# A change to a kernel

A Trainium2 kernel in Tile for eight cores. Each change is traced through the code before it is run; then its result is given, and at the end why.

## The inputs

From the reference program:

~~~python
kernel_name = 'mk_macaron_d2_jaxref_r8_ed6a13'
~~~

The reference program's inputs, by name, type and shape, before any split over the cores:

~~~text
L0_attn_x: bfloat16 [4, 256, 256]
L0_attn_Wq: bfloat16 [2048, 256]
L0_attn_Wk: bfloat16 [512, 256]
L0_attn_Wv: bfloat16 [512, 256]
L0_attn_Wo: bfloat16 [256, 2048]
L0_ffn_w_gate_up: bfloat16 [2048, 256]
L0_ffn_w_down: bfloat16 [256, 1024]
L1_attn_W_qkv: bfloat16 [768, 256]
L1_attn_W_o: bfloat16 [256, 256]
L1_ffn_gate_w: bfloat16 [8, 256]
L1_ffn_w_gate: bfloat16 [8, 256, 176]
L1_ffn_w_up: bfloat16 [8, 256, 176]
L1_ffn_w_down: bfloat16 [8, 176, 256]
L1_ffn_sw_gate: bfloat16 [256, 704]
L1_ffn_sw_up: bfloat16 [256, 704]
L1_ffn_sw_down: bfloat16 [704, 256]
L1_ffn_shared_gate_w: bfloat16 [256, 1]
~~~

## The kernel

This version passes the check below. Lines that stand in the diff are not repeated here, as marked.

~~~python
import numpy as np
import ml_dtypes
from concourse import bass, mybir
from concourse.libnrt import PhysicalAddress
from concourse.replica_groups import get_dma_mask_from_physical, logical_to_physical_core_id
F32 = mybir.dt.float32
BF = mybir.dt.bfloat16
FH = mybir.dt.float16
FR = mybir.dt.float32r
ALU = mybir.AluOpType
ACT = mybir.ActivationFunctionType
AX = mybir.AxisListType
NEG = -1.0e30
TOK = ("core_a", "core_b")
# ... lines 15 to 27 stand in the diff
    inv0 = 1.0 / 10000.0 ** (np.arange(0, 128, 2, dtype=np.float32) / 128)
    inv1 = 1.0 / 10000.0 ** (np.arange(0, 16, 2, dtype=np.float32) / 16)
    ident = np.eye(128, dtype=np.float32)
    perm0 = np.zeros((128, 128), np.float32)
    for m in range(128):
        if m < 64:
            perm0[m + 64, m] = -1.0
        else:
            perm0[m - 64, m] = 1.0
    perm1 = np.zeros((128, 128), np.float32)
    for m in range(128):
        if m % 2 == 0:
            perm1[m + 1, m] = -1.0
        else:
            perm1[m - 1, m] = 1.0
    rowm = np.zeros((128, 8), np.float32)
    for p in range(128):
        rowm[p, p // 16] = 1.0
    i = np.arange(128)[:, None]
    j = np.arange(128)[None, :]
    tri = np.where(j <= i, 0.0, NEG).astype(np.float32)
    zero = np.zeros((128, 128), np.float32)
    halves = []
    tabs = []
    for half in range(2):
        pos = np.arange(128, dtype=np.float32) + 128 * half
        f0 = np.repeat(inv0, 2)[:, None] * pos[None, :]
        f1 = np.tile(np.repeat(inv1, 2), 8)[:, None] * pos[None, :]
        m0 = tri if half == 0 else zero
# ... lines 57 to 63 stand in the diff
    statf = np.concatenate([ident, perm0, np.ones((128, 128), np.float32)], axis=1).astype(np.float32)
    return masks, tabs, stat, statf, rowm
def _peer(arm, r):
    lg = arm.logical - arm.logical % 8 + r
    ph = logical_to_physical_core_id(lg, 0, trn_type="TRN2")
    return PhysicalAddress.from_phys(ph), get_dma_mask_from_physical(arm.pa.phys, ph)
def kernel(tc, ins, outs):
    nc = tc.nc
    out = outs[0]
    POOL = mybir.EngineType.Pool
    mask_np, tab_np, stat_np, statf_np, rowm_np = _tables()
    mask_d = nc.inline_tensor(mask_np, name="mask_tab")
    tab_d = nc.inline_tensor(tab_np, name="rope_tab")
    statf_d = nc.inline_tensor(statf_np, name="statf_tab")
    stat_d = nc.inline_tensor(stat_np, name="stat_tab")
    rowm_d = nc.inline_tensor(rowm_np, name="rowm_tab")
    with (
        tc.tile_pool(name="const", bufs=1) as cp,
        tc.tile_pool(name="wts", bufs=1) as wp,
        tc.tile_pool(name="work", bufs=2) as sp,
        tc.tile_pool(name="small", bufs=4) as mp,
# ... lines 85 to 98 stand in the diff
        tabs = cp.tile([128, 4 * 128], F32, name="tabs")
        rowm = cp.tile([128, 8], F32, name="rowm")
        nGU = wp.tile([128, 8, 256], BF, name="nGU")
        nD = wp.tile([128, 2, 512], BF, name="nD")
        nQ = wp.tile([128, 8, 256], BF, name="nQ")
        nK = wp.tile([128, 2, 256], BF, name="nK")
        nV = wp.tile([128, 2, 256], BF, name="nV")
        nO = wp.tile([128, 2, 1024], BF, name="nO")
# ... lines 107 to 154 stand in the diff
        tab1 = tabs[:, 256:512].rearrange("p (a t) -> p a t", a=2)
        mask0 = masks[:, 0:128]
# ... lines 157 to 173 stand in the diff
            if copy_flip[0]:
                nc.vector.tensor_copy(dst, src)
            else:
                nc.scalar.copy(dst, src)
        def transpose_into(dst, blocks):
            ps = psB("tps", BF)
            for i, b in enumerate(blocks):
                nc.tensor.transpose(ps[:, i * 128:(i + 1) * 128], b, identb[:])
# ... lines 182 to 218 stand in the diff
                                   [nO[:, b, hd * 128:(hd + 1) * 128] for hd in range(4 * q, 4 * q + 4) for b in range(2)])
# ... lines 220 to 242 stand in the diff
                for i, t in enumerate(srcs):
                    for k in range(2):
                        nc.tensor.transpose(ps[:, (2 * i + k) * 128:(2 * i + k + 1) * 128],
                                            t[:, k * 128:(k + 1) * 128], ident)
                n = 2 * len(srcs)
# ... lines 248 to 290 stand in the diff
                ps = psB("rb")
                nc.tensor.matmul(ps[:, 0:128], lhsT=ones, rhs=D[:], start=True, stop=True)
# ... lines 293 to 460 stand in the diff
                L = mp.tile([128, 9], F32, name="L")
                nc.vector.tensor_scalar(L[:], pr[:, 0:9], r[:], None, ALU.mult)
                m8 = mp.tile([128, 8], F32, name="m8")
                nc.vector.max(m8[:], L[:, 0:8])
                nb = mp.tile([128, 1], F32, name="nb")
                nc.vector.tensor_scalar(nb[:], m8[:, 0:1], m8[:, 1:2], -0.5, ALU.add, ALU.mult)
                th = mp.tile([128, 9], F32, name="th")
                nc.scalar.activation(th[:, 0:8], L[:, 0:8], ACT.Tanh, bias=nb[:])
                nc.scalar.activation(th[:, 8:9], L[:, 8:9], ACT.Tanh, scale=0.5)
                qr = mp.tile([128, 1], F32, name="qr")
                nc.vector.tensor_scalar(qr[:], r[:], 0.25, None, ALU.mult)
                cw = mp.tile([128, 9], F32, name="cw")
                nc.vector.tensor_scalar(cw[:], th[:], 1.0, qr[:], ALU.add, ALU.mult)
                nc.vector.scalar_tensor_tensor(cw[:, 0:8], L[:, 0:8], m8[:, 1:2], cw[:, 0:8], ALU.is_ge, ALU.mult)
                h = sp.tile([128, 2112], FH, name="hmoe", bufs=1)
                hT = sp.tile([128, 17, 128], FH, name="hmT", bufs=1)
                ps_o = psC("mo")
                done = [0]
                def down(upto):
                    n0, n1 = done[0], (17 if upto == 2112 else upto // 128)
                    while n0 < n1:
                        n = min(8, n1 - n0)
                        ps = psB("hT", FH)
                        full = 0
                        for i in range(n):
                            c = n0 + i
                            w = 64 if c == 16 else 128
                            nc.tensor.transpose(ps[0:w, i * 128:(i + 1) * 128], h[:, c * 128:c * 128 + w], ident)
                            full += w == 128
                        if full:
                            evac(hT[:, n0:n0 + full, :].rearrange("p c t -> p (c t)"), ps[:, 0:full * 128])
                        if full < n:
                            evac(hT[0:64, 16, :], ps[0:64, full * 128:(full + 1) * 128])
                        for i in range(n):
                            c = n0 + i
                            w = 64 if c == 16 else 128
                            nc.tensor.matmul(ps_o[:, 0:256], lhsT=hT[0:w, c, :], rhs=wD[0:w, c, :],
                                             start=(c == 0), stop=(c == 16))
# ... lines 499 to 536 stand in the diff
                cc.remote_dma(fin[:, me, :], x6[:], remote_sem=cc.sems[5], pid=pa.pnc, routing_id=pa.rid, dma_engine_mask=mk)
                if me == 0:
                    cc.wait_inc(cc.sems[5], 96, acquire=[fin[:]])
            nc.sync.dma_start(out=out.rearrange("b (h p) f -> p (b h) f", p=128), in_=fin[:])
~~~

## The check

Each version is built for the chip and then run in the instruction-level simulator with its race detector on. The run must end, and the outputs must be finite and agree with the reference within bounds. A version can fail by a data race, a semaphore race, a deadlock, NaN or inf, wrong values, a read of memory that it has not written, or a refusal by the build. The simulator fills memory that was never written with NaN and refuses most reads of bytes that still belong to an earlier tile. Tile gives a tile its slot at its first write; tiles of one tag take their slots in the order in which the code first writes them, while other ready work may be reordered; a deadlock over slots is found when the kernel is built. The race detector takes semaphore waits and drains, with what follows from them, as order. Queue order serves between TensorE's matmuls and transposes, except in the row-tile case below; on another engine it does not order a compute instruction's write after an earlier compute instruction's read, whatever the distance. It also counts as data races, when nothing orders them, two engines on one PSUM bank and 32-partition quadrant, reads included; two matmuls from different row tiles of one tiling mode into one bank and quadrant; and two Pool instructions in which different Q7 cores both read or both write the same 16 partitions, the cores being counted from each operand's start partition. A wait on an engine's compute instruction covers its earlier compute instructions. Most reads of SBUF or PSUM bytes last written under another tensor's name are refused, padding included.

## Change 1, to the kernel above

~~~diff
--- before.py
+++ after.py
@@ -15,13 +15,11 @@
 def input_shard_spec():
     return {
         "L0_attn_x": (TOK, "hbm", None),
-        "L0_ffn_w_gate_up": ("hbm", None),
         "L0_ffn_w_down": (None, "hbm"),
         "L0_attn_Wq": ("hbm", None),
         "L0_attn_Wk": ("hbm", None),
         "L0_attn_Wv": ("hbm", None),
         "L0_attn_Wo": (None, "hbm"),
-        "L1_attn_W_qkv": ("hbm", None),
         "L1_attn_W_o": (None, "hbm"),
     }
 def _tables():
@@ -57,7 +55,8 @@
         m1 = np.full((128, 128), NEG, np.float32) if half == 0 else zero
         halves.append(np.concatenate(
             [m0, tri, m1], axis=1))
-        tabs.append(np.concatenate([np.cos(f0), np.sin(f0), np.cos(f1), np.sin(f1)], axis=1))
+        sp0 = np.roll(np.sin(f0), 64, axis=0)
+        tabs.append(np.concatenate([np.cos(f0), sp0, np.cos(f1), np.sin(f1)], axis=1))
     masks = np.concatenate(halves).astype(ml_dtypes.bfloat16)
     tabs = np.concatenate(tabs).astype(np.float32)
     stat = np.concatenate([ident, perm1], axis=1).astype(np.float16)
@@ -85,14 +84,14 @@
         tc.tile_pool(name="ps", bufs=1, space=bass.MemoryType.PSUM) as pp,
     ):
         def psA(name="A"):
-            return pp.tile([128, 1024], F32, name=name, tag="A", bufs=2)
+            return pp.tile([128, 512], F32, name=name, tag="A", bufs=4)
         def psB(name="B", dt=F32):
             return pp.tile([128, 512 if dt == F32 else 1024], dt, name=name, tag="B", bufs=3)
         def psC(name="C"):
             return pp.tile([128, 512], F32, name=name, tag="C", bufs=1)
         stat = cp.tile([128, 256], FH, name="stat")
         statf = cp.tile([128, 384], F32, name="statf")
-        permr = cp.tile([128, 128], FR, name="permr")
+        permr = cp.tile([128, 256], FR, name="permr")
         identb = cp.tile([128, 128], BF, name="identb")
         xin = cp.tile([128, 256], BF, name="xin")
         masks = cp.tile([128, 3 * 128], BF, name="masks")
@@ -107,48 +106,52 @@
         nQKV1 = wp.tile([128, 3, 256], BF, name="nQKV1")
         nO1 = wp.tile([128, 2, 128], BF, name="nO1")
         nGW = wp.tile([8, 256], BF, name="nGW")
+        nc.sync.dma_start(out=xin[:], in_=ins["L0_attn_x"][0])
+        ha = nc.scalar.partition_id() % 2
         nc.sync.dma_start(out=stat[:], in_=stat_d[:, :])
-        nc.scalar.dma_start(out=xin[:], in_=ins["L0_attn_x"][0])
-        gu = ins["L0_ffn_w_gate_up"].rearrange("(b p) h -> p b h", p=128)
-        nc.sync.dma_start(out=nGU[:, 0:4], in_=gu[:, 0:4])
-        nc.scalar.dma_start(out=nGU[:, 4:8], in_=gu[:, 4:8])
+        gu = ins["L0_ffn_w_gate_up"]
+        for q in range(2):
+            nc.scalar.dma_start(out=nGU[:, 4 * q:4 * q + 4],
+                                in_=gu[bass.ds(ha * 512 + 1024 * q, 512), :].rearrange("(b p) h -> p b h", p=128))
         nc.sync.dma_start(out=nD[:], in_=ins["L0_ffn_w_down"].rearrange("(b p) i -> p b i", p=128))
-        wq = ins["L0_attn_Wq"].rearrange("(b p) h -> p b h", p=128)
-        nc.sync.dma_start(out=nK[:], in_=ins["L0_attn_Wk"].rearrange("(b p) h -> p b h", p=128))
-        nc.sync.dma_start(out=nV[:], in_=ins["L0_attn_Wv"].rearrange("(b p) h -> p b h", p=128))
-        nc.sync.dma_start(out=nQ[:], in_=wq)
         half = nc.sync.partition_id() % 2
-        nc.sync.dma_start(out=tabs[:], in_=tab_d[bass.ds(half * 128, 128), :])
-        nc.sync.dma_start(out=masks[:], in_=mask_d[bass.ds(half * 128, 128), :])
-        nc.sync.dma_start(out=statf[:], in_=statf_d[:, :])
-        nc.gpsimd.tensor_copy(permr[:], statf[:, 128:256])
-        nc.gpsimd.tensor_copy(identb[:], stat[:, 0:128])
-        nc.sync.dma_start(out=nO[:], in_=ins["L0_attn_Wo"].rearrange("(b p) i -> p b i", p=128))
-        nc.sync.dma_start(out=nQKV1[:], in_=ins["L1_attn_W_qkv"].rearrange("(b p) h -> p b h", p=128))
-        nc.sync.dma_start(out=nO1[:], in_=ins["L1_attn_W_o"].rearrange("(b p) h -> p b h", p=128))
-        nc.sync.dma_start(out=rowm[:], in_=rowm_d[:, :])
-        nc.sync.dma_start(out=nGW[:], in_=ins["L1_ffn_gate_w"][:, :])
+        def load2():
+            nc.sync.dma_start(out=nK[:], in_=ins["L0_attn_Wk"].rearrange("(b p) h -> p b h", p=128))
+            nc.sync.dma_start(out=nV[:], in_=ins["L0_attn_Wv"].rearrange("(b p) h -> p b h", p=128))
+            nc.sync.dma_start(out=nQ[:], in_=ins["L0_attn_Wq"].rearrange("(b p) h -> p b h", p=128))
+            nc.sync.dma_start(out=statf[:], in_=statf_d[:, :])
+            nc.sync.dma_start(out=tabs[:], in_=tab_d[bass.ds(half * 128, 128), :])
+            nc.sync.dma_start(out=masks[:], in_=mask_d[bass.ds(half * 128, 128), :])
+            nc.gpsimd.tensor_copy(permr[:], statf[:, 0:256])
+            nc.sync.dma_start(out=nO[:], in_=ins["L0_attn_Wo"].rearrange("(b p) i -> p b i", p=128))
+            for i in range(3):
+                nc.sync.dma_start(out=nQKV1[:, i, :], in_=ins["L1_attn_W_qkv"][bass.ds(half * 128 + i * 256, 128), :])
+            nc.sync.dma_start(out=nO1[:], in_=ins["L1_attn_W_o"].rearrange("(b p) h -> p b h", p=128))
+            nc.sync.dma_start(out=nGW[:], in_=ins["L1_ffn_gate_w"][:, :])
+            nc.sync.dma_start(out=rowm[:], in_=rowm_d[:, :])
         wG = wp.tile([128, 2, 2112], BF, name="wG")
         wU = wp.tile([128, 2, 2112], BF, name="wU")
         wD = wp.tile([128, 17, 256], BF, name="wD")
         wR = wp.tile([128, 2, 9], BF, name="wR")
-        for k in range(2):
+        sgw = wp.tile([128, 2, 1], BF, name="sgw")
+        def load3():
+            for k in range(2):
+                nc.sync.dma_start(out=sgw[:, k, :], in_=ins["L1_ffn_shared_gate_w"][k * 128:(k + 1) * 128, :])
             for (t, rn, sn) in ((wG, "L1_ffn_w_gate", "L1_ffn_sw_gate"), (wU, "L1_ffn_w_up", "L1_ffn_sw_up")):
-                nc.sync.dma_start(
-                    out=t[:, k, 0:1408].rearrange("p (e i) -> p e i", e=8),
-                    in_=ins[rn][:, k * 128:(k + 1) * 128, :].rearrange("e p i -> p e i"))
-                nc.sync.dma_start(out=t[:, k, 1408:2112], in_=ins[sn][k * 128:(k + 1) * 128, :])
-        nc.sync.dma_start(out=wD[:, 0:11, :],
-                          in_=ins["L1_ffn_w_down"].rearrange("e i h -> (e i) h").rearrange("(c p) h -> p c h", p=128))
-        sd = ins["L1_ffn_sw_down"]
-        nc.sync.dma_start(out=wD[:, 11:16, :], in_=sd[0:640, :].rearrange("(c p) h -> p c h", p=128))
-        nc.sync.dma_start(out=wD[0:64, 16, :], in_=sd[640:704, :])
-        sgw = wp.tile([128, 2, 1], BF, name="sgw")
-        for k in range(2):
-            nc.sync.dma_start(out=sgw[:, k, :], in_=ins["L1_ffn_shared_gate_w"][k * 128:(k + 1) * 128, :])
+                for k in range(2):
+                    nc.sync.dma_start(
+                        out=t[:, k, 0:1408].rearrange("p (e i) -> p e i", e=8),
+                        in_=ins[rn][:, k * 128:(k + 1) * 128, :].rearrange("e p i -> p e i"))
+                    nc.sync.dma_start(out=t[:, k, 1408:2112], in_=ins[sn][k * 128:(k + 1) * 128, :])
+        def load4():
+            nc.sync.dma_start(out=wD[:, 0:11, :],
+                              in_=ins["L1_ffn_w_down"].rearrange("e i h -> (e i) h").rearrange("(c p) h -> p c h", p=128))
+            sd = ins["L1_ffn_sw_down"]
+            nc.sync.dma_start(out=wD[:, 11:16, :], in_=sd[0:640, :].rearrange("(c p) h -> p c h", p=128))
+            nc.sync.dma_start(out=wD[0:64, 16, :], in_=sd[640:704, :])
         ident = stat[:, 0:128]
-        perm0 = permr[:]
-        perm1 = stat[:, 128:256]
+        rot0 = (permr[:, 0:128], permr[:, 128:256])
+        rot1 = (ident, stat[:, 128:256])
         identf = statf[:, 0:128]
         ones = statf[:, 256:384]
         tab0 = tabs[:, 0:256].rearrange("p (a t) -> p a t", a=2)
@@ -157,17 +160,20 @@
         mask1 = masks[:, 128:384]
         epsm = cp.tile([128, 1], F32, name="epsm")
         nc.gpsimd.memset(epsm[:], -0.5)
-        G1 = wp.tile([128, 2, 3072], BF, name="G1")
-        G2 = wp.tile([128, 2, 3072], BF, name="G2")
-        G3 = wp.tile([128, 2, 3072], BF, name="G3")
+        nc.gpsimd.tensor_copy(identb[:], ident)
         m1 = wp.tile([128, 3072], BF, name="m1")
         m2 = wp.tile([128, 3072], BF, name="m2")
         m3 = wp.tile([128, 3072], BF, name="m3")
+        o1 = wp.tile([128, 3072], BF, name="o1")
+        o2 = wp.tile([128, 3072], BF, name="o2")
+        o3 = wp.tile([128, 3072], BF, name="o3")
+        W1, W2, W3 = (m1, o1), (m2, o2), (m3, o3)
         k0o = wp.tile([128, 512], FR, name="k0o")
         v0o = wp.tile([128, 512], FH, name="v0o")
-        kv1o = wp.tile([128, 512], FH, name="kv1o")
+        kv1 = wp.tile([128, 528], FH, name="kv1")
+        kv1o = wp.tile([128, 528], FH, name="kv1o")
         fin = wp.tile([128, 8, 256], BF, name="fin")
-        nc.gpsimd.memset(fin[:], 0.0)
+        nc.vector.memset(fin[:], 0.0)
         copy_flip = [0]
         def evac(dst, src):
             copy_flip[0] ^= 1
@@ -182,37 +188,32 @@
             evac(dst, ps[:, 0:len(blocks) * 128])
         with tc.collective(
             replica_groups=[list(range(8))],
-            shared_outs=[G1[:], G2[:], G3[:], k0o[:], v0o[:], kv1o[:], fin[:]],
-            sems=7,
+            shared_outs=[o1[:], o2[:], o3[:], k0o[:], v0o[:], kv1o[:], fin[:]],
+            sems=8,
         ) as cc:
-            def share(mine, gathered, sem):
-                for arm in tc.SwitchCoreId([POOL], n=128):
-                    me = arm.logical % 8
-                    dsts = []
-                    for r in (me, me ^ 1):
-                        pa, mk = _peer(arm, r)
-                        dsts.append(bass.Dst(gathered[:, me % 2, :], rid=pa.rid, pnc=pa.pnc, write_sem=sem.sem))
-                    cc.remote_dma_fused([bass.RemoteDMATransfer(dma_engine_mask=0xFFFF, src=mine[:], dsts=dsts)])
-                cc.wait_inc(sem, 32, acquire=[gathered[:]])
             def to_partner(mine, other, sem):
                 for arm in tc.SwitchCoreId([POOL], n=128):
                     me = arm.logical % 8
                     pa, mk = _peer(arm, me ^ 1)
-                    cc.remote_dma(other[:], mine[:], remote_sem=sem, pid=pa.pnc, routing_id=pa.rid, dma_engine_mask=mk)
-                cc.wait_inc(sem, 16, acquire=[other[:]])
-            for hk in range(2):
-                transpose_into(m1[:, hk * 1024:(hk + 1) * 1024],
-                               [nGU[:, b, hk * 128:(hk + 1) * 128] for b in range(8)])
-            transpose_into(m1[:, 2048:3072],
-                           [nD[:, b, ic * 128:(ic + 1) * 128] for ic in range(4) for b in range(2)])
-            share(m1, G1, cc.sems[0])
+                    cc.remote_dma(other, mine, remote_sem=sem, pid=pa.pnc, routing_id=pa.rid, dma_engine_mask=mk)
+                cc.wait_inc(sem, 16, acquire=[other])
+            def prep1():
+                for hk in range(2):
+                    transpose_into(m1[:, hk * 1024:(hk + 1) * 1024],
+                                   [nGU[:, b, hk * 128:(hk + 1) * 128] for b in range(8)])
+                to_partner(m1[:, 0:2048], o1[:, 0:2048], cc.sems[0])
+                transpose_into(m1[:, 2048:3072],
+                               [nD[:, b, ic * 128:(ic + 1) * 128] for ic in range(4) for b in range(2)])
+                to_partner(m1[:, 2048:3072], o1[:, 2048:3072], cc.sems[7])
+                nc.gpsimd.memset(nK[:, 0, 0:1], 0.0)
+                load2()
             def prep2():
                 for hk in range(2):
                     transpose_into(m2[:, hk * 1024:(hk + 1) * 1024],
                                    [nQ[:, b, hk * 128:(hk + 1) * 128] for b in range(8)])
                 transpose_into(m2[:, 2048:3072],
                                [t[:, b, hk * 128:(hk + 1) * 128] for t in (nK, nV) for hk in range(2) for b in range(2)])
-                share(m2, G2, cc.sems[1])
+                to_partner(m2[:], o2[:], cc.sems[1])
             def prep3():
                 for q in range(2):
                     transpose_into(m3[:, q * 1024:(q + 1) * 1024],
@@ -220,23 +221,43 @@
                 transpose_into(m3[:, 2048:3072],
                                [nQKV1[:, b, hk * 128:(hk + 1) * 128] for hk in range(2) for b in range(3)]
                                + [nO1[:, b, :] for b in range(2)])
-                share(m3, G3, cc.sems[2])
+                to_partner(m3[:], o3[:], cc.sems[2])
+                nc.gpsimd.memset(sgw[:, 0, :], 0.0)
+                load3()
                 ps = psB("gwps", BF)
                 for k in range(2):
                     nc.tensor.transpose(ps[:, k * 8:(k + 1) * 8], nGW[:, k * 128:(k + 1) * 128], identb[0:8, 0:8])
                 for k in range(2):
                     nc.vector.tensor_copy(wR[:, k, 0:8], ps[:, k * 8:(k + 1) * 8])
-                    nc.vector.tensor_copy(wR[:, k, 8:9], sgw[:, k, :])
-            def stats(x):
+                    nc.gpsimd.tensor_copy(wR[:, k, 8:9], sgw[:, k, :])
+            def stats0(x):
                 st = mp.tile([128, 6], F32, name="st")
                 mv = mp.tile([128, 2], F32, name="mv")
-                r = mp.tile([128, 1], F32, name="r")
                 nc.vector.bn_stats(st[:], x)
                 nc.vector.bn_aggr(mv[:], st[:])
+                nm = mp.tile([128, 1], F32, name="nmean")
+                nc.vector.tensor_scalar(nm[:], mv[:, 0:1], -1.0, None, ALU.mult)
                 ve = mp.tile([128, 1], F32, name="ve")
-                nc.vector.tensor_scalar(ve[:], mv[:, 1:2], 1e-5, None, ALU.add)
+                nc.gpsimd.tensor_scalar(ve[:], mv[:, 1:2], 1e-5, None, ALU.add)
+                r = mp.tile([128, 1], F32, name="r")
                 nc.gpsimd.tensor_tensor(r[:], ve[:], epsm[:], ALU.pow)
-                return mv, r
+                return nm, r
+            def stats(x, s):
+                nm = mp.tile([128, 1], F32, name="nmean")
+                nc.vector.tensor_scalar(nm[:], s[:], -1.0 / 256, None, ALU.mult)
+                sq = sp.tile([128, 256], F32, name="sq")
+                ss = mp.tile([128, 1], F32, name="ss2")
+                nc.scalar.activation(sq[:], x, ACT.Square, bias=nm[:], accum_out=ss[:])
+                ve = mp.tile([128, 1], F32, name="ve")
+                nc.gpsimd.tensor_scalar(ve[:], ss[:], 1.0 / 256, 1e-5, ALU.mult, ALU.add)
+                r = mp.tile([128, 1], F32, name="r")
+                nc.gpsimd.tensor_tensor(r[:], ve[:], epsm[:], ALU.pow)
+                return nm, r
+            def residual(ps, c, x):
+                xn = sp.tile([128, 256], F32, name="xres", bufs=3)
+                s = mp.tile([128, 1], F32, name="xsum")
+                nc.vector.scalar_tensor_tensor(xn[:], ps, c, x, ALU.mult, ALU.add, accum_out=s[:])
+                return xn, s
             def transposed(xb, lo=None):
                 ps = psB("xps", FH)
                 srcs = [xb] if lo is None else [xb, lo]
@@ -248,43 +269,44 @@
                 xT = sp.tile([128, n, 128], FH, name="xT%d" % n)
                 nc.vector.tensor_copy(xT[:].rearrange("p k t -> p (k t)"), ps[:, 0:n * 128])
                 return xT
-            def centred(x, mv, split=False):
+            def centred(x, nm, split=False):
                 xb = sp.tile([128, 256], FH, name="xb")
-                nc.vector.tensor_scalar(xb[:], x, mv[:, 0:1], None, ALU.subtract)
+                nc.vector.tensor_scalar(xb[:], x, nm[:], None, ALU.add)
                 if not split:
                     return xb, None
                 xl = sp.tile([128, 256], FH, name="xl")
-                nc.vector.scalar_tensor_tensor(xl[:], x, mv[:, 0:1], xb[:], ALU.subtract, ALU.subtract)
+                nc.vector.scalar_tensor_tensor(xl[:], x, nm[:], xb[:], ALU.add, ALU.subtract)
                 return xb, xl
-            def ffn(x, G):
-                mv, r = stats(x)
-                xb = sp.tile([128, 256], FH, name="xb")
-                nc.vector.tensor_scalar(xb[:], x, mv[:, 0:1], r[:], ALU.subtract, ALU.mult)
-                xT = transposed(xb)
+            def ffn(x, nm, r):
+                xb, _ = centred(x, nm)
+                D = sp.tile([128, 128], FH, name="Dx")
+                nc.vector.tensor_scalar(D[:], ident, r[:], None, ALU.mult)
+                px = psB("xps")
+                for k in range(2):
+                    nc.tensor.matmul(px[:, k * 128:(k + 1) * 128], lhsT=xb[:, k * 128:(k + 1) * 128], rhs=D[:],
+                                     start=True, stop=True)
+                xT = sp.tile([128, 2, 128], FH, name="xTf")
+                nc.vector.tensor_copy(xT[:].rearrange("p k t -> p (k t)"), px[:, 0:256])
                 ps_o = psC("ffo")
-                wg = G[:, 0, 0:2048].rearrange("p (k o) -> p k o", k=2)
-                wu = G[:, 1, 0:2048].rearrange("p (k o) -> p k o", k=2)
                 hT = sp.tile([128, 8, 128], FH, name="hT")
                 for q in range(2):
-                    ps = psA("ffg")
-                    for w, o in ((wg, 0), (wu, 512)):
+                    w = W1[q]
+                    ps = [psA("ffg"), psA("ffu")]
+                    for u in range(2):
                         for c in range(4):
                             for k in range(2):
-                                nc.tensor.matmul(ps[:, o + c * 128:o + (c + 1) * 128],
-                                                 lhsT=w[:, k, (4 * q + c) * 128:(4 * q + c + 1) * 128],
+                                o = k * 1024 + u * 512 + c * 128
+                                nc.tensor.matmul(ps[u][:, c * 128:(c + 1) * 128], lhsT=w[:, o:o + 128],
                                                  rhs=xT[:, k, :], start=(k == 0), stop=(k == 1))
                     sg = sp.tile([128, 512], FH, name="sg")
-                    nc.scalar.activation(sg[:], ps[:, 0:512], ACT.Silu)
+                    nc.scalar.activation(sg[:], ps[0][:], ACT.Silu)
                     nc.vector.tensor_tensor(hT[:, 4 * q:4 * q + 4, :].rearrange("p c t -> p (c t)"),
-                                            ps[:, 512:1024], sg[:], ALU.mult)
-                    for c in range(4):
-                        ic = 4 * q + c
-                        nc.tensor.matmul(ps_o[:, 0:256], lhsT=hT[:, ic, :],
-                                         rhs=G[:, q, 2048 + c * 256:2048 + (c + 1) * 256],
-                                         start=(ic == 0), stop=(ic == 7))
-                xn = sp.tile([128, 256], F32, name="xres", bufs=3)
-                nc.vector.scalar_tensor_tensor(xn[:], ps_o[:, 0:256], 0.5, x, ALU.mult, ALU.add)
-                return xn
+                                            ps[1][:], sg[:], ALU.mult)
+                for ic in range(8):
+                    nc.tensor.matmul(ps_o[:, 0:256], lhsT=hT[:, ic, :],
+                                     rhs=W1[ic // 4][:, 2048 + (ic % 4) * 256:2048 + (ic % 4 + 1) * 256],
+                                     start=(ic == 0), stop=(ic == 7))
+                return residual(ps_o[:, 0:256], 0.5, x)
             def rope_tables(r, tab):
                 D = sp.tile([128, 128], F32, name="Dr")
                 nc.vector.tensor_scalar(D[:], identf, r[:], None, ALU.mult)
@@ -293,168 +315,171 @@
                 cs = sp.tile([128, 2, 128], F32, name="cs")
                 nc.vector.tensor_tensor(cs[:], tab, ps[:, 0:128].unsqueeze(1).to_broadcast([128, 2, 128]), ALU.mult)
                 return cs
-            def rope(dst, ps, cs, perm, scale, n, dt):
-                qb = sp.tile([128, n, 128], dt, name="qb%d" % n)
-                nc.scalar.activation(qb[:].rearrange("p n t -> p (n t)"), ps, ACT.Copy, scale=scale)
+            def rope(dst, ps, cs, rot, scale, n, dt):
+                t = sp.tile([128, 2, n, 128], dt, name="rt%d" % n)
+                p3 = ps.rearrange("p (n t) -> p n t", n=n)
+                for a in range(2):
+                    nc.vector.tensor_tensor(t[:, a], p3, cs[:, a, :].unsqueeze(1).to_broadcast([128, n, 128]), ALU.mult)
                 pr = psB("rot")
-                nc.tensor.matmul(pr[:, 0:n * 128], lhsT=perm, rhs=qb[:].rearrange("p n t -> p (n t)"), start=True, stop=True)
-                t1 = sp.tile([128, n, 128], F32, name="t1_%d" % n)
-                t2 = sp.tile([128, n, 128], F32, name="t2_%d" % n)
-                nc.vector.scalar_tensor_tensor(t1[:], ps.rearrange("p (n t) -> p n t", n=n), scale,
-                                               cs[:, 0, :].unsqueeze(1).to_broadcast([128, n, 128]), ALU.mult, ALU.mult)
-                nc.vector.tensor_tensor(t2[:], pr[:, 0:n * 128].rearrange("p (n t) -> p n t", n=n),
-                                        cs[:, 1, :].unsqueeze(1).to_broadcast([128, n, 128]), ALU.mult)
-                nc.gpsimd.tensor_tensor(dst.rearrange("p (n t) -> p n t", n=n), t1[:], t2[:], ALU.add)
-            def softmax(ps, heads):
-                nm = mp.tile([128, heads], F32, name="nm")
-                ss = mp.tile([128, heads], F32, name="ss")
-                P = sp.tile([128, heads, 256], FH, name="P")
-                s3 = ps[:].rearrange("p (h k) -> p h k", h=heads)
-                nc.vector.tensor_reduce(nm[:], s3, AX.X, ALU.max, negate=True)
-                for h in range(heads):
-                    nc.scalar.activation(P[:, h, :], s3[:, h, :], ACT.Exp, bias=nm[:, h:h + 1],
-                                         accum_out=ss[:, h:h + 1])
-                rs = mp.tile([128, heads], F32, name="rs")
-                nc.vector.reciprocal(rs[:], ss[:])
-                return P, rs
-            def attn0(x):
-                mv, r = stats(x)
-                xT = transposed(*centred(x, mv, True))
+                for a in range(2):
+                    nc.tensor.matmul(pr[:, 0:n * 128], lhsT=rot[a], rhs=t[:, a].rearrange("p n t -> p (n t)"),
+                                     start=(a == 0), stop=(a == 1))
+                nc.scalar.activation(dst, pr[:, 0:n * 128], ACT.Copy, scale=scale)
+            def attn0(x, nm, r):
+                xT = transposed(*centred(x, nm, True))
                 cs = rope_tables(r, tab0)
-                kT = sp.tile([128, 512], FR, name="k0")
-                vv = sp.tile([128, 512], FH, name="v0")
+                kT = sp.tile([128, 512], FR, name="k0", bufs=1)
+                vv = sp.tile([128, 512], FH, name="v0", bufs=1)
                 ps = psA("k0")
                 for g in range(4):
                     for k in range(4):
                         o = 2048 + (k % 2) * 256 + (g % 2) * 128
-                        nc.tensor.matmul(ps[:, g * 128:(g + 1) * 128], lhsT=G2[:, g // 2, o:o + 128], rhs=xT[:, k, :],
+                        nc.tensor.matmul(ps[:, g * 128:(g + 1) * 128], lhsT=W2[g // 2][:, o:o + 128], rhs=xT[:, k, :],
                                          start=(k == 0), stop=(k == 3))
-                rope(kT[:], ps[:, 0:512], cs, perm0, 1.0, 4, FR)
-                to_partner(kT, k0o, cc.sems[3])
+                rope(kT[:], ps[:], cs, rot0, 1.0, 4, FR)
+                to_partner(kT[:], k0o[:], cc.sems[3])
+                ps = psA("v0")
                 for s in range(2):
                     for k in range(2):
                         o = 2560 + k * 256
-                        nc.tensor.matmul(ps[:, 512 + s * 256:512 + (s + 1) * 256], lhsT=xT[:, k, :],
-                                         rhs=G2[:, s, o:o + 256], start=(k == 0), stop=(k == 1))
-                nc.scalar.activation(vv[:], ps[:, 512:1024], ACT.Copy, scale=r[:])
-                to_partner(vv, v0o, cc.sems[6])
-                qT = sp.tile([128, 16, 128], FR, name="qT", bufs=1)
+                        nc.tensor.matmul(ps[:, s * 256:(s + 1) * 256], lhsT=xT[:, k, :],
+                                         rhs=W2[s][:, o:o + 256], start=(k == 0), stop=(k == 1))
+                nc.scalar.activation(vv[:], ps[:], ACT.Copy, scale=r[:])
+                to_partner(vv[:], v0o[:], cc.sems[6])
+                nc.gpsimd.memset(wD[:, 0, 0:1], 0.0)
+                load4()
+                qT = [sp.tile([128, 4, 128], FR, name="qT%d" % i, bufs=1) for i in range(4)]
                 for c4 in range(4):
                     pq = psA("q0")
                     for c in range(4):
                         h = 4 * c4 + c
                         for k in range(4):
                             o = (k % 2) * 1024 + (h % 8) * 128
-                            nc.tensor.matmul(pq[:, c * 128:(c + 1) * 128], lhsT=G2[:, h // 8, o:o + 128],
+                            nc.tensor.matmul(pq[:, c * 128:(c + 1) * 128], lhsT=W2[h // 8][:, o:o + 128],
                                              rhs=xT[:, k, :], start=(k == 0), stop=(k == 3))
-                    rope(qT[:, 4 * c4:4 * c4 + 4, :].rearrange("p c t -> p (c t)"), pq[:, 0:512], cs, perm0,
-                         float(128 ** -0.5), 4, FR)
+                    rope(qT[c4][:].rearrange("p c t -> p (c t)"), pq[:], cs, rot0, float(128 ** -0.5), 4, FR)
                 ps_o = psC("ao")
-                for g in range(4):
+                for u in range(8):
+                    g = u // 2
+                    go = (g + 2) % 4
                     S = psA("S")
-                    for b in range(2):
+                    s4 = S[:].rearrange("p (h b k) -> p h b k", h=2, b=2)
+                    for hh in range(2):
+                        h = 2 * u + hh
+                        q = qT[h // 4][:, h % 4, :]
+                        o = hh * 256
+                        nc.tensor.matmul(S[:, o:o + 128], lhsT=q, rhs=kT[:, g * 128:(g + 1) * 128],
+                                         start=True, stop=True)
+                        nc.tensor.matmul(S[:, o + 128:o + 256], lhsT=q, rhs=k0o[:, go * 128:(go + 1) * 128],
+                                         start=True, stop=False)
+                        nc.tensor.matmul(S[:, o + 128:o + 256], lhsT=ident, rhs=mask0, start=False, stop=True)
+                    mx = mp.tile([128, 2], F32, name="mx")
+                    ss = mp.tile([128, 2], F32, name="ss")
+                    rs = mp.tile([128, 2], F32, name="rs")
+                    P = sp.tile([128, 2, 256], FH, name="P0", bufs=3)
+                    s3 = S[:].rearrange("p (h k) -> p h k", h=2)
+                    nc.vector.tensor_reduce(mx[:], s3, AX.X, ALU.max, negate=True)
+                    for hh in range(2):
+                        nc.scalar.activation(P[:, hh, :], s3[:, hh, :], ACT.Exp, bias=mx[:, hh:hh + 1],
+                                             accum_out=ss[:, hh:hh + 1])
+                    nc.vector.reciprocal(rs[:], ss[:])
+                    Dh = sp.tile([128, 2, 128], FH, name="Dh", bufs=3)
+                    for hh in range(2):
+                        nc.vector.tensor_scalar(Dh[:, hh, :], ident, rs[:, hh:hh + 1], None, ALU.mult)
+                    pt = psB("pt")
+                    for kb in range(2):
                         for hh in range(2):
-                            h = 4 * g + 2 * b + hh
-                            o = b * 512 + hh * 256
-                            nc.tensor.matmul(S[:, o:o + 128], lhsT=qT[:, h, :], rhs=kT[:, g * 128:(g + 1) * 128],
+                            nc.tensor.matmul(pt[:, kb * 256 + hh * 128:kb * 256 + (hh + 1) * 128],
+                                             lhsT=P[:, hh, kb * 128:(kb + 1) * 128], rhs=Dh[:, hh, :],
                                              start=True, stop=True)
-                            nc.tensor.matmul(S[:, o + 128:o + 256], lhsT=qT[:, h, :],
-                                             rhs=k0o[:, g * 128:(g + 1) * 128], start=True, stop=False)
-                            nc.tensor.matmul(S[:, o + 128:o + 256], lhsT=ident, rhs=mask0, start=False, stop=True)
-                    P, rs = softmax(S, 4)
-                    PT = sp.tile([128, 2, 512], FH, name="PT")
-                    pts = [psB("pt0"), psB("pt1")]
-                    for h in range(4):
-                        Dh = sp.tile([128, 128], FH, name="Dh")
-                        nc.vector.tensor_scalar(Dh[:], ident, rs[:, h:h + 1], None, ALU.mult)
-                        for kb in range(2):
-                            nc.tensor.matmul(pts[kb][:, h * 128:(h + 1) * 128], lhsT=P[:, h, kb * 128:(kb + 1) * 128],
-                                             rhs=Dh[:], start=True, stop=True)
-                    nc.vector.tensor_copy(PT[:, 0, :], pts[0][:])
-                    nc.scalar.copy(PT[:, 1, :], pts[1][:])
+                    PT = sp.tile([128, 512], FH, name="PT0", bufs=3)
+                    evac(PT[:], pt[:])
                     ot = psB("ot")
-                    nc.tensor.matmul(ot[:], lhsT=vv[:, g * 128:(g + 1) * 128], rhs=PT[:, 0, :],
+                    nc.tensor.matmul(ot[:, 0:256], lhsT=vv[:, g * 128:(g + 1) * 128], rhs=PT[:, 0:256],
                                      start=True, stop=False)
-                    nc.tensor.matmul(ot[:], lhsT=v0o[:, g * 128:(g + 1) * 128], rhs=PT[:, 1, :],
+                    nc.tensor.matmul(ot[:, 0:256], lhsT=v0o[:, go * 128:(go + 1) * 128], rhs=PT[:, 256:512],
                                      start=False, stop=True)
-                    aT = sp.tile([128, 4, 128], FH, name="aT")
-                    evac(aT[:].rearrange("p c t -> p (c t)"), ot[:])
-                    for c in range(4):
-                        h = 4 * g + c
-                        nc.tensor.matmul(ps_o[:, 0:256], lhsT=aT[:, c, :],
-                                         rhs=G3[:, h // 8, (h % 8) * 256:(h % 8 + 1) * 256],
+                    aT = sp.tile([128, 2, 128], FH, name="aT", bufs=3)
+                    evac(aT[:].rearrange("p c t -> p (c t)"), ot[:, 0:256])
+                    for hh in range(2):
+                        h = 2 * u + hh
+                        nc.tensor.matmul(ps_o[:, 0:256], lhsT=aT[:, hh, :],
+                                         rhs=W3[h // 8][:, (h % 8) * 256:(h % 8 + 1) * 256],
                                          start=(h == 0), stop=(h == 15))
-                xn = sp.tile([128, 256], F32, name="xres", bufs=3)
-                nc.vector.tensor_tensor(xn[:], ps_o[:, 0:256], x, ALU.add)
-                return xn
-            def w1(rc, k):
-                o = 2048 + k * 384 + (rc % 3) * 128
-                return G3[:, rc // 3, o:o + 128]
-            def attn1(x):
-                mv, r = stats(x)
-                xT = transposed(centred(x, mv)[0])
+                return residual(ps_o[:, 0:256], 1.0, x)
+            def attn1(x, nm, r):
+                xT = transposed(centred(x, nm)[0])
                 cs = rope_tables(r, tab1)
-                kv = sp.tile([128, 512], FH, name="kv1")
-                ps = psA("qk1")
-                for rc in (2, 3, 0, 1):
+                kT, v1 = kv1[:, 0:256], kv1[:, 256:528].rearrange("p (h d) -> p h d", d=17)
+                def proj(b):
+                    ps = psA("qk1")
+                    for c in range(2):
+                        for k in range(2):
+                            o = 2048 + k * 384 + b * 128
+                            nc.tensor.matmul(ps[:, c * 128:(c + 1) * 128], lhsT=W3[c][:, o:o + 128], rhs=xT[:, k, :],
+                                             start=(k == 0), stop=(k == 1))
+                    return ps
+                ps = proj(1)
+                rope(kT, ps[:, 0:256], cs, rot1, 1.0, 2, FH)
+                ps = psA("v1")
+                for c in range(2):
                     for k in range(2):
-                        nc.tensor.matmul(ps[:, rc * 128:(rc + 1) * 128], lhsT=w1(rc, k), rhs=xT[:, k, :],
+                        o = 2048 + k * 384 + 256
+                        nc.tensor.matmul(ps[:, c * 128:(c + 1) * 128], lhsT=xT[:, k, :], rhs=W3[c][:, o:o + 128],
                                          start=(k == 0), stop=(k == 1))
-                for k in range(2):
-                    o = 2048 + k * 384 + 128
-                    nc.tensor.matmul(ps[:, 512:768], lhsT=xT[:, k, :], rhs=G3[:, 1, o:o + 256],
-                                     start=(k == 0), stop=(k == 1))
-                rope(kv[:, 0:256], ps[:, 256:512], cs, perm1, 1.0, 2, FH)
-                nc.scalar.activation(kv[:, 256:512], ps[:, 512:768], ACT.Copy, scale=r[:])
-                to_partner(kv, kv1o, cc.sems[4])
+                nc.scalar.activation(v1[:, :, 0:16], ps[:, 0:256].rearrange("p (h d) -> p h d", d=16), ACT.Copy, scale=r[:])
+                to_partner(kv1[:], kv1o[:], cc.sems[4])
+                ps = proj(0)
                 qT = sp.tile([128, 256], FH, name="q1T", bufs=1)
-                rope(qT[:], ps[:, 0:256], cs, perm1, 0.25, 2, FH)
+                rope(qT[:], ps[:, 0:256], cs, rot1, 0.25, 2, FH)
                 qm = sp.tile([128, 8, 256], FH, name="qm", bufs=1)
                 for j in range(8):
                     nc.vector.tensor_scalar(qm[:, j, :], qT[:], rowm[:, j:j + 1], None, ALU.mult)
                 py = psC("y1")
+                p17 = py[:, 0:272].rearrange("p (h d) -> p h d", d=17)
+                pt = PT = None
+                for u in range(8):
+                    S = psA("S")
+                    s3 = S[:].rearrange("p (h k) -> p h k", h=2)
+                    for hh in range(2):
+                        h = 2 * u + hh
+                        c, j = h // 8, h % 8
+                        o = hh * 256
+                        for t, off, cc_ in ((kv1, 0, c), (kv1o, 128, 1 - c)):
+                            nc.tensor.matmul(S[:, o + off:o + off + 128], lhsT=qm[:, j, c * 128:(c + 1) * 128],
+                                             rhs=t[:, cc_ * 128:(cc_ + 1) * 128], start=True, stop=False)
+                            nc.tensor.matmul(S[:, o + off:o + off + 128], lhsT=ident,
+                                             rhs=mask1[:, off:off + 128], start=False, stop=True)
+                    mx = mp.tile([128, 2], F32, name="mx")
+                    P = sp.tile([128, 2, 256], FH, name="P1", bufs=3)
+                    nc.vector.tensor_reduce(mx[:], s3, AX.X, ALU.max, negate=True)
+                    for hh in range(2):
+                        nc.scalar.activation(P[:, hh, :], s3[:, hh, :], ACT.Exp, bias=mx[:, hh:hh + 1])
+                    pt = psB("pt", FH)
+                    for hh in range(2):
+                        for kb in range(2):
+                            i = hh * 2 + kb
+                            nc.tensor.transpose(pt[:, i * 128:(i + 1) * 128], P[:, hh, kb * 128:(kb + 1) * 128], ident)
+                    PT = sp.tile([128, 4, 128], FH, name="PT1", bufs=3)
+                    evac(PT[:].rearrange("p c t -> p (c t)"), pt[:, 0:512])
+                    for hh in range(2):
+                        h = 2 * u + hh
+                        for kb, t, ho in ((0, kv1, h), (1, kv1o, (h + 8) % 16)):
+                            nc.tensor.matmul(py[:, h * 17:(h + 1) * 17], lhsT=PT[:, hh * 2 + kb, :],
+                                             rhs=t[:, 256 + ho * 17:256 + (ho + 1) * 17], start=(kb == 0), stop=(kb == 1))
                 rsa = sp.tile([128, 16], F32, name="rsa", bufs=1)
-                for g in range(4):
-                    S = psA("S")
-                    for b in range(2):
-                        for hh in range(2):
-                            h = 4 * g + 2 * b + hh
-                            c, j = h // 8, h % 8
-                            o = b * 512 + hh * 256
-                            for t, off in ((kv, 0), (kv1o, 128)):
-                                nc.tensor.matmul(S[:, o + off:o + off + 128], lhsT=qm[:, j, c * 128:(c + 1) * 128],
-                                                 rhs=t[:, c * 128:(c + 1) * 128], start=True, stop=False)
-                                nc.tensor.matmul(S[:, o + off:o + off + 128], lhsT=ident,
-                                                 rhs=mask1[:, off:off + 128], start=False, stop=True)
-                    P, rs = softmax(S, 4)
-                    nc.vector.tensor_copy(rsa[:, 4 * g:4 * g + 4], rs[:])
-                    PT = sp.tile([128, 8, 128], FH, name="PT")
-                    pt = psB("pt", FH)
-                    for h in range(4):
-                        for kb in range(2):
-                            i = h * 2 + kb
-                            nc.tensor.transpose(pt[:, i * 128:(i + 1) * 128], P[:, h, kb * 128:(kb + 1) * 128], ident)
-                    evac(PT[:].rearrange("p c t -> p (c t)"), pt[:])
-                    for hh in range(4):
-                        h = 4 * g + hh
-                        for kb, t in ((0, kv), (1, kv1o)):
-                            nc.tensor.matmul(py[:, h * 16:(h + 1) * 16], lhsT=PT[:, hh * 2 + kb, :],
-                                             rhs=t[:, 256 + h * 16:256 + (h + 1) * 16], start=(kb == 0), stop=(kb == 1))
+                nc.vector.reciprocal(rsa[:], p17[:, :, 16])
                 yb = sp.tile([128, 256], FH, name="yb")
-                nc.vector.tensor_tensor(yb[:].rearrange("p (h d) -> p h d", h=16),
-                                        py[:, 0:256].rearrange("p (h d) -> p h d", h=16),
+                nc.vector.tensor_tensor(yb[:].rearrange("p (h d) -> p h d", h=16), p17[:, :, 0:16],
                                         rsa[:].unsqueeze(2).to_broadcast([128, 16, 16]), ALU.mult)
                 yT = transposed(yb)
                 ps_o = psC("a1o")
                 for k in range(2):
-                    nc.tensor.matmul(ps_o[:, 0:256], lhsT=yT[:, k, :], rhs=G3[:, k, 2816:3072],
+                    nc.tensor.matmul(ps_o[:, 0:256], lhsT=yT[:, k, :], rhs=W3[k][:, 2816:3072],
                                      start=(k == 0), stop=(k == 1))
-                xn = sp.tile([128, 256], F32, name="xres", bufs=3)
-                nc.vector.tensor_tensor(xn[:], ps_o[:, 0:256], x, ALU.add)
-                return xn
-            def moe(x, last):
-                mv, r = stats(x)
-                xT = transposed(*centred(x, mv, True))
+                return residual(ps_o[:, 0:256], 1.0, x)
+            def moe(x, nm, r, last):
+                xT = transposed(*centred(x, nm, True))
                 pr = psB("rt")
                 for k in range(4):
                     nc.tensor.matmul(pr[:, 0:9], lhsT=xT[:, k, :], rhs=wR[:, k % 2, :], start=(k == 0), stop=(k == 3))
@@ -499,38 +524,45 @@
                         n0 += n
                     done[0] = n0
                 for j in range(6):
-                    ps = psA("mg")
-                    for w, o in ((wG, 0), (wU, 512)):
+                    pg, pu = psA("mg"), psA("mu")
+                    for w, p in ((wG, pg), (wU, pu)):
                         for k in range(2):
-                            nc.tensor.matmul(ps[:, o:o + 352], lhsT=xT[:, k, :], rhs=w[:, k, j * 352:(j + 1) * 352],
+                            nc.tensor.matmul(p[:, 0:352], lhsT=xT[:, k, :], rhs=w[:, k, j * 352:(j + 1) * 352],
                                              start=(k == 0), stop=(k == 1))
                     sg = sp.tile([128, 352], FH, name="sgm")
-                    nc.scalar.activation(sg[:], ps[:, 0:352], ACT.Silu, scale=r[:])
+                    nc.scalar.activation(sg[:], pg[:, 0:352], ACT.Silu, scale=r[:])
                     if j < 4:
                         for e in range(2):
                             nc.vector.scalar_tensor_tensor(
-                                h[:, j * 352 + e * 176:j * 352 + (e + 1) * 176], ps[:, 512 + e * 176:512 + (e + 1) * 176],
+                                h[:, j * 352 + e * 176:j * 352 + (e + 1) * 176], pu[:, e * 176:(e + 1) * 176],
                                 cw[:, 2 * j + e:2 * j + e + 1], sg[:, e * 176:(e + 1) * 176], ALU.mult, ALU.mult)
                     else:
-                        nc.vector.scalar_tensor_tensor(h[:, j * 352:(j + 1) * 352], ps[:, 512:864], cw[:, 8:9], sg[:],
+                        nc.vector.scalar_tensor_tensor(h[:, j * 352:(j + 1) * 352], pu[:, 0:352], cw[:, 8:9], sg[:],
                                                        ALU.mult, ALU.mult)
                     if j > 0:
                         down(j * 352)
                 down(2112)
                 if last:
                     xn = sp.tile([128, 256], BF, name="xfin", bufs=1)
-                else:
-                    xn = sp.tile([128, 256], F32, name="xres", bufs=3)
-                nc.vector.tensor_tensor(xn[:], ps_o[:, 0:256], x, ALU.add)
-                return xn
+                    nc.vector.tensor_tensor(xn[:], ps_o[:, 0:256], x, ALU.add)
+                    return xn
+                return residual(ps_o[:, 0:256], 1.0, x)
+            nm, r = stats0(xin[:])
+            prep1()
             prep2()
-            x1 = ffn(xin[:], G1)
+            nc.gpsimd.memset(kv1[:], 1.0)
+            x1, s = ffn(xin[:], nm, r)
+            nm, r = stats(x1[:], s)
             prep3()
-            x2 = attn0(x1[:])
-            x3 = ffn(x2[:], G1)
-            x4 = moe(x3[:], False)
-            x5 = attn1(x4[:])
-            x6 = moe(x5[:], True)
+            x2, s = attn0(x1[:], nm, r)
+            nm, r = stats(x2[:], s)
+            x3, s = ffn(x2[:], nm, r)
+            nm, r = stats(x3[:], s)
+            x4, s = moe(x3[:], nm, r, False)
+            nm, r = stats(x4[:], s)
+            x5, s = attn1(x4[:], nm, r)
+            nm, r = stats(x5[:], s)
+            x6 = moe(x5[:], nm, r, True)
             for arm in tc.SwitchCoreId([POOL], n=128):
                 me = arm.logical % 8
                 pa, mk = _peer(arm, 0)
~~~

### Trace

1. The hunks, in order.
   - Shard spec: `L0_ffn_w_gate_up` and `L1_attn_W_qkv` become whole inputs.
   - `_tables`: the layer-0 sine is rolled by 64 rows.
   - Pools: tag A goes from 2 x [128,1024] to 4 x [128,512]; `permr` doubles.
   - Loads: register offsets `ha` (scalar) and `half` (sync); loads split into `load2`, `load3`, `load4`.
   - Tiles: G1..G3 give way to o1..o3; `kv1` and `kv1o` are 528 wide; `fin` is zeroed on vector.
   - Collective: `share` is gone, `to_partner` takes access patterns, 8 semaphores.
   - Statistics: `stats0`, `stats`, `residual`, with accumulator outputs.
   - ffn, attn0 and attn1 rewritten for (mine, other) order, rope and moe changed too; new call sequence.

2. Gate/up rows. `gu[bass.ds(ha * 512 + 1024 * q, 512), :]` gives half 0 rows 0:512 and 1024:1536, and half 1 rows 512:1024 and 1536:2048. Each piece fills four 128-row blocks of `nGU`. In m1, hk 0 takes columns 0:1024, with gate blocks 0..3 at 0:512 and up blocks at 512:1024. The ffn reads `o = k * 1024 + u * 512 + c * 128`: the first is 0 and the last is 1024+512+384 = 1920, ending at 2048. `nD` holds 512 columns of the down weight, matching the 512 hidden rows of that half. The register is read on scalar and used by scalar's DMA.

3. QKV rows. `half * 128 + i * 256` gives 0/256/512 or 128/384/640, one q, k and v block each. m3 puts them at 2048+hk*384+b*128; the output weight starts at 2048+768 = 2816, as `W3[k][:, 2816:3072]` reads.

4. Does mine-first order break the partner's data? In attn0, q head h uses W2[h//8] and group h//4 = u//2, the code's `g`. The partner lists its own groups first, so its copy of g sits at `(g + 2) % 4`; both `k0o` and `v0o` are read with `go`. In attn1, K uses c locally and 1-c remotely, and V uses h and `(h + 8) % 16`. For h = 15 the remote index is 7, at columns 256+119 to 256+136. The last local V ends at 256+272 = 528, the tile's width. The output weights follow the same local order.

5. Rope. The old form multiplied the rotated vector by sin at the output row. The new one multiplies first, so row p must carry sin of the row it feeds. `perm0` sends p = m+64 to m, and p = m-64 to m; `np.roll(..., 64)` gives row p the value of (p-64) mod 128, correct both ways. `perm1` exchanges neighbours of one pair, whose frequencies are equal through `np.repeat(inv1, 2)`, so no roll is owed. `permr` receives ident and perm0 from `statf[:, 0:256]`. The two rot matmuls use start at a = 0 and accumulate at a = 1 into one bank, nothing between them opening another group there. Operand types match: FR with FR, FH with FH.

6. PSUM. A is 4 slots of 2 KiB, B is 3 and C is 1: eight banks. ffn holds two A slots per q, moe two per j; attn0 takes k0, v0, q0 and S one after another. C in attn1: `y1` is first written before `a1o`, and its last reader, the `yb` multiply, precedes the transpose feeding `a1o`. Each slot wait is therefore met by work that does not depend on the waiter. In `y1`, each 17-column group finishes with its kb = 1 matmul before the next start. A start clears bits, not finished data, as the Trainium skill's PSUM page states, so earlier columns stay whole. 16*17 = 272 columns fit a bank.

7. Who writes the ones columns? `nc.gpsimd.memset(kv1[:], 1.0)` covers all 528 columns. K overwrites 0:256, and V writes `v1[:, :, 0:16]`, leaving column 16 of each head. `to_partner(kv1[:], kv1o[:], cc.sems[4])` carries them across. Denominator `p17[:, :, 16]` is then the sum over both key blocks. Tile tracks the memset before both writers and the send after them.

8. Semaphores. Before/after uses: 0 and 7 for the two m1 pieces, 1 m2, 2 m3, 3 k, 6 v, 4 kv1, 5 fin. Indices 0..7 match `sems=8`. Each but 5 receives one partner send and is waited once for 16. The final 96 is unchanged, so its eight senders cannot each add 16; engine masks narrower for some peers would account for it, and no line here alters them. Both cores of a pair issue sends in the same order, and a send precedes its own wait, so no cycle forms. The two o1 regions are disjoint.

9. Could the gating memsets jam the queues? `memset(nK[:, 0, 0:1])` precedes `load2`; the nK DMA overwrites it, so no zero survives. `sgw` and `wD` likewise. nO and nQKV1, needed by m3, are in `load2`, whose gate touches only `nK`. In `load3` the DMA into `sgw[:, 0, :]` waits on the Pool memset of those bytes, and `wR[:, k, 8:9]` waits on the `sgw` DMAs. In `load4` the DMA into `wD[:, 0:11, :]` waits on the memset of `wD[:, 0, 0:1]`. No gate depends on a later stage, so no cycle. `wD[0:64, 16, :]` is still read only to row 64.

10. Statistics. `residual` gives x_new and its row sum; op1 is add, the accumulation is over the row, s in F32. `nm = -s/256`; Square with bias nm sums (x-mean)^2, and `ss/256 + 1e-5` goes to the pow -0.5. `stats0` takes the mean and variance from bn_aggr. `centred` adds nm. In ffn, `D = ident * r` as rhs with lhsT xb gives the transposed, scaled token block: xb[t,f]*r[t]. All Pool operands are in SBUF, starting at partition 0. The Trainium skill does not give the vector accumulator's exact reduction, but with add no other reading is natural.

11. attn0 data. `pt` at kb*256+hh*128 holds the normalised transposed weights, `PT[:, 0:256]` the own keys and `256:512` the partner's. `ot` accumulates both over 256 columns, then `aT[:, hh, :]` multiplies the W3 rows of head h. Mask use is unchanged: only the partner half in layer 0, both in layer 1.

12. `fin` zeroed on vector: could a peer's write land before it? The memset precedes the collective that lists `fin[:]` in `shared_outs`, and core 0's peers write only after x6, which follows several exchanges with their partners. Whether the collective's ready signal waits for vector lies in the builder; tracking `shared_outs` as an access would cover it, and Tile orders across engines. This is the place with least printed support, though no printed line breaks it.

13. Space. G1..G3 free 36,864 bytes per partition, and o1..o3 take 18,432. The new buffers (rt4 8 KiB, P0/P1/PT0/PT1 at 3 KiB each) are mostly offset by removed qb4, t1_4, t2_4, P and PT. Growth is not a concern.

14. Weighing: layout, rotation, semaphore counts and PSUM occupancy all close. The riskiest new accesses are the partner-order reads of `kv1o`, closed by `(h + 8) % 16` and `1 - c`, and the `fin` memset, closed by `shared_outs`. The forecast is a pass, with remaining doubt over the vector accumulator and `fin`.

Verdict before the run: it passes the check (chance of passing: 80 in 100).

### Result

The version passed the check.

## Why change 1 passed

A near version failed with a data race:

~~~text
concourse.bass_interp.WorkerRaceCondition: Worker process crashed during simulation: 1 (exit code 1)
Worker 1 raised bass_rust.RaceCondition: Multi-core race on fin_153: prior op issued by core 0, current op issued by core 5 (detected on core 0)
WRITE(fin_153) without proper synchronization with prior op WRITE(fin_153) which is core 0 Pool instruction #10, but this WRITE is only synchronized with core 0 Pool instructions through #4.
Prior Instruction I-1557 :  PL Memset wait:S[DMAHOSTGEN0_88]>=16 out=[dt.bfloat16@fin_153_set:[[2048, 128], [1, 2048]]] mode=Const constant=0  update:S[Pool_88]++1 layer=timed_kernel
[cut]
~~~

From that version to this one:

~~~diff
--- before.py
+++ after.py
@@ -174,4 +174,5 @@
         kv1o = wp.tile([128, 528], FH, name="kv1o")
         fin = wp.tile([128, 8, 256], BF, name="fin")
+        nc.vector.memset(fin[:], 0.0)
         copy_flip = [0]
         def evac(dst, src):
@@ -555,5 +556,4 @@
             prep3()
             x2, s = attn0(x1[:], nm, r)
-            nc.gpsimd.memset(fin[:], 0.0)
             nm, r = stats(x2[:], s)
             x3, s = ffn(x2[:], nm, r)
~~~

The place most easily broken is the zeroing of `fin` on core 0. Every core ends by pushing `x6[:]` into `fin[:, me, :]` of core 0, and six of the eight cores are neither core 0 nor its partner. Core 5 exchanges data only with core 4, so no `to_partner` count links core 0's progress to core 5. What can link them is the opening of the collective, which lists `fin[:]` in `shared_outs`.

Here `nc.vector.memset(fin[:], 0.0)` stands before `tc.collective`. Changing the engine from Pool to vector does no harm, since Tile orders the engines by the accesses to `fin`.

The near version issued `nc.gpsimd.memset(fin[:], 0.0)` after `attn0`, inside the open collective. The message names the pair: I-1557, a Pool `Memset` that is core 0 Pool instruction #10, against a write issued by core 5 that is "only synchronized with core 0 Pool instructions through #4". Moving the memset ahead of the collective puts it under the opening signal; that this signal is the link is likely, since the printed message does not name it.

The deciding rule comes from the message: a peer's write needs order after the owner's last write of those bytes, and lateness in the program gives none.

On a chip. No chip run of this version is shown, and a pass in the simulator leaves that open.

The trace in hindsight. The forecast was right. Step 12 decided it: it picked the `fin` memset and named `shared_outs` as cover, but left the ready signal to the builder. Its other ground, that peers write "after x6, which follows several exchanges with their partners", is true but orders nothing for cores 2 to 7, whose partners are not core 0; the near run shows lateness is no order. The pass settles that doubt for this placement, and the vector accumulator doubt of step 10 for the simulator. Step 8 guessed at engine masks to explain 96, which is six times 16, not eight.

To carry over. When the clearing of a buffer that peers write moves in a multi-core kernel, check that it precedes the opening of the collective listing that buffer, or that some chain of counts reaches every writing core; exchanges within pairs do not reach the other pairs.
